# A change to a kernel

A Trainium2 kernel in raw Bass. Each change is traced through the code before it is run; then its result is given, and at the end why.

## The inputs

From the reference program:

~~~python
kernel_name = 'mk_gnn_preln_d2_gnn_r8_3a7a0c'
~~~

The reference program's inputs, by name, type and shape:

~~~text
x: float32 [6250, 512]
src: int32 [100000]
dst: int32 [100000]
edge_attr_4: float32 [100000, 4]
edge_attr_8: float32 [100000, 8]
L0_gnn_W_self: float32 [512, 512]
L0_gnn_b_self: float32 [512]
L0_gnn_W_neigh: float32 [512, 512]
L0_gnn_gamma: float32 [512]
L0_gnn_beta: float32 [512]
L0_gnn_alpha: float32 []
L1_gnn_W_up0: float32 [128, 128]
L1_gnn_W_up1: float32 [128, 128]
L1_gnn_W_mlp1: float32 [8, 64]
L1_gnn_W_mlp2: float32 [64, 64]
L1_gnn_W_mlp3: float32 [64, 64]
L1_gnn_W_mlp4: float32 [64, 512]
L1_gnn_W_out0: float32 [256, 128]
L1_gnn_W_out1: float32 [256, 128]
~~~

## The kernel

This version passes the check below. Parts that the changes do not touch are left out, as marked.

~~~python
import math
from contextlib import ExitStack
import numpy as np
import concourse.bass as bass
from concourse import mybir
F32 = mybir.dt.float32
F32R = mybir.dt.float32r
I32 = mybir.dt.int32
ALU = mybir.AluOpType
ACT = mybir.ActivationFunctionType
AX = mybir.AxisListType
P = 128
N_NODES, D = 6250, 512
N_EDGES = 100000
KC = D // P
NT = -(-N_NODES // P)
NP = NT * P
WINDOW_ROWS = NP + P
TJ = 4
GE = TJ * P
NG = -(-N_EDGES // GE)
MUL = 128
HID = 64
BASIS = 8
HALF = GE // 2
LN_EPS = 1e-5
SILU_2MOM = 1.679177
AVG_NEIGHBORS = 10.0
AW = D + 1
NW = NG // 2
B_SLOTS, B_LAG = 4, 5
# ... lines 32 to 49 stand in the diff
            return ctx.enter_context(nc.sbuf_tensor(name, shape, dt))
        def sem(name):
            return ctx.enter_context(nc.semaphore(name))
        def carve(arena, sizes):
            views, at = [], 0
            for shape in sizes:
                n = math.prod(shape)
                v = arena[:, at:at + n]
                if len(shape) == 2:
                    v = v.rearrange("p (a b) -> p a b", a=shape[0])
                if len(shape) == 3:
                    v = v.rearrange("p (a b c) -> p a b c", a=shape[0], b=shape[1])
                views.append(v)
                at += n
            assert at <= arena.shape[1], (at, arena.shape)
            return views
        big = sb("big", [P, NT * D])
# ... lines 67 to 77 left out
        more_f, zero_f, prefix_f, from_start, from_end, bound_row = [
            v[0:1, :] for v in carve(net, [(NG,)] * 6)]
        alpha_bc = sb("alpha_bc", [P, 1])
        eps_t = sb("eps_t", [P, 1])
        ident = sb("ident", [P, P])
        iota_n = sb("iota_n", [P, P])
        window_start = sb("window_start", [P, NT])
# ... lines 85 to 94 stand in the diff
        rstd = sb("rstd", [P, 2, 1])
        shift = sb("shift", [P, 2, 1])
        stats2 = sb("stats2", [P, 2, 6])
        mean_var2 = sb("mean_var2", [P, 2, 2])
        std2 = sb("std2", [P, 2, 1])
        rstd2 = sb("rstd2", [P, 2, 1])
# ... lines 101 to 106 left out
        rows_alone = sb("rows_alone", [P, B_SLOTS - 2, TJ * D])
        hn_t, res_t, dst_r, dst_c, start_c = carve(
            rows_alone[:, :, :].rearrange("p a b -> p (a b)"), [(2, D), (2, D), (2 * GE,), (NG * TJ,), (NG,)])
        dst_r_i, dst_c_i, start_bc = dst_r[0:GP, :].bitcast(I32), dst_c.bitcast(I32), start_c.bitcast(I32)
        up_t = rows_alone[:, 0, 0:2 * D].rearrange("p (a b) -> p a b", a=2)
        zero = lo[:, 0:2, :].rearrange("p a n -> p (a n)")[:, 0:AW].bitcast(F32)
# ... lines 113 to 129 stand in the diff
        s_held = sem("s_waits_held")
        s_wn = sem("s_w_neigh_in")
        s_w = sem("s_weights_in")
        s_dst = sem("s_dst_rows_in")
# ... lines 134 to 136 left out
        s_meta_made = sem("s_meta_made")
        s_meta_out = sem("s_meta_out")
# ... lines 139 to 146 left out
        def hold(eng):
            eng.sem_inc(s_held, 1)
        class Chain:
            def __init__(self, eng, s, base=0):
                self.eng, self.s, self.base, self.n = eng, s, base, 0
            def link(self, ins):
                self.n += 1
                ins.then_inc(self.s, 1)
                self.eng.wait_ge(self.s, self.base + self.n)
# ... lines 156 to 164 left out
        def has(n, back=0, least=0):
# ... lines 166 to 180 left out
        class EdgeSemsB:
            def __init__(self, name, slots):
# ... lines 183 to 191 left out
                self.staged = sem(f"{name}_staged")
                self.stage_free = sem(f"{name}_stage_free")
                self.added = sem(f"{name}_added")
# ... lines 195 to 215 left out
        class EdgeSemsD:
            def __init__(self, name, slots):
                self.slots = slots
                self.bufs = min(2, slots)
                self.hidden_in = [sem(f"{name}_hidden_in{s}") for s in range(slots)]
                self.idx_in = [sem(f"{name}_idx_in{s}") for s in range(slots)]
                self.rows_in = [sem(f"{name}_rows_in{s}") for s in range(slots)]
                self.relw = sem(f"{name}_rel_window")
# ... lines 224 to 230 stand in the diff
                self.T_copied = sem(f"{name}_sum_transposed_copied")
                self.o = sem(f"{name}_output_maps")
                self.staged = sem(f"{name}_staged")
                self.stage_free = sem(f"{name}_stage_free")
                self.added = sem(f"{name}_added")
        dm = EdgeSemsD("d", D_SLOTS)
        dx = EdgeSemsD("dx", 1)
        s_dw = sem("d_weights_in")
        s_attr = sem("d_edge_attributes_in")
        s_dst_d = sem("d_dst_columns_in")
        s_rel_d = sem("d_rel_chain")
        s_dw_scaled = sem("d_weights_scaled")
        def general_pass(eng, x, step):
# ... lines 244 to 246 left out
            with eng.If(any_more > 0):
                first = eng.value_load(meta_row[0:1, first_at:first_at + 1], min_val=0, max_val=NG - 1)
                span = eng.value_load(meta_row[0:1, span_at:span_at + 1], min_val=1, max_val=NG)
# ... lines 250 to 260 left out
        def _(sp):
            sp.dma_start(dst_r_i[:, :], dst_rows).then_inc(s_dst, 16)
            def move_a(n, s, r):
                if has(n, 2):
                    sp.wait_ge(a_res, n - 1)
                if has(n):
                    sp.dma_start(xt[:, s, :], x[bass.ds(n * P, P), :]).then_inc(a_x_in[s], 16)
                if has(n, 2):
                    sp.dma_start(resid[bass.ds((n - 2) * P, P), :], res_t[:, s, :]).then_inc(a_res_out[s], 16)
                if has(n, 4):
                    sp.wait_ge(a_hn, n - 3)
                    sp.dma_start(table0[bass.ds((n - 4) * P, P), :], hn_t[:, s, :]).then_inc(a_hn_out[s], 16)
                if isinstance(n, int) and n == 1:
                    sp.dma_start(wn_sb, w_neigh.rearrange("(c p) n -> p c n", p=P)).then_inc(s_wn, 16)
                    sp.dma_start(dst_c_i[:, :], dst_cols).then_inc(s_dst_cols, 16)
                    load_first()
                if isinstance(n, int) and n == 3:
                    load_rest()
# ... lines 279 to 284 stand in the diff
                sp.dma_start(w2_sb, w_mlp2).then_inc(s_w, 16)
                sp.dma_start(w3_sb, w_mlp3).then_inc(s_w, 16)
                sp.dma_start(alpha_bc[:, :], alpha).then_inc(s_w, 16)
# ... lines 288 to 295 stand in the diff
                sp.wait_ge(out_sems[0], (NT + 1) // 2 * 16)
                sp.wait_ge(out_sems[1], NT // 2 * 16)
            rounds(sp, move_a, NT + 4)
# ... lines 299 to 301 left out
            def idx_b(x_, g, i, s, k):
                sp.wait_ge(x_.hi, k * TJ + 1)
                sp.dma_start(src_idx[s][:, :], src_g[bass.ds(g, 1), :, :].rearrange("a p j -> (a p) j")
                             ).then_inc(x_.idx_in[s], 16)
# ... lines 306 to 335 left out
            def move_c(n, s, r):
                if has(n):
                    if has(n, 2):
                        sp.wait_ge(c_var, n - 1)
                    sp.dma_start(acc_t[:, s, :], acc0[bass.ds(n * P, P), :]).then_inc(c_acc_in[s], 16)
                if has(n, 4):
                    sp.wait_ge(c_x2, n - 3)
                if has(n, 2):
                    sp.dma_start(res_c[:, s, :], resid[bass.ds((n - 2) * P, P), :]).then_inc(c_res_in[s], 16)
                if has(n, 4):
                    sp.dma_start(out[bass.ds((n - 4) * P, P), :], x2_t[:, s, :]).then_inc(c_x2_out[s], 16)
                if has(n, 5):
                    sp.wait_ge(c_upc, n - 4)
                    sp.dma_start(table1[bass.ds((n - 5) * P, P), :], up_t[:, 1 - s, :]).then_inc(c_up_out[1 - s], 16)
            rounds(sp, move_c, NT + 5)
            landed(c_x2_out)
# ... lines 352 to 359 stand in the diff
            sp.dma_start(wout_sb[:, 2:4, :], w_out1.rearrange("(c p) n -> p c n", p=P)).then_inc(s_dw, 16)
            def inputs_d(x_, g, s, k):
                sp.wait_ge(x_.prod, k * TJ + 1)
                sp.dma_start(src_idx[s][:, :], src_g[bass.ds(g, 1), :, :].rearrange("a p j -> (a p) j")
                             ).then_inc(x_.idx_in[s], 16)
                sp.wait_ge(x_.prod, k * TJ + TJ)
                sp.dma_start(h3_in[:, s, :], hidden[bass.ds(g, 1), :, :].rearrange("a p n -> (a p) n")
# ... lines 367 to 369 left out
            sp.dma_start(attr, attr_cols).then_inc(s_attr, 16)
            with sp.Fori(1, NG // D_SLOTS) as i:
                for s in range(D_SLOTS):
                    k = i * D_SLOTS + s
                    inputs_d(dm, k, s, k)
            barrier(sp, 5)
            general_pass(sp, dx, lambda x_, g, w, k: inputs_d(x_, g, 0, k))
        @block.gpsimd
        def _(pool):
            nc.gpsimd.memset(ident[:, :], 0.0).then_inc(s_pool_const, 1)
            nc.gpsimd.memset(ones[:, :].bitcast(F32), 1.0)
# ... lines 381 to 386 stand in the diff
                           allow_small_or_imprecise_dtypes=True)
            nc.gpsimd.iota(from_end, pattern=[[-1, NG]], base=NG, channel_multiplier=0,
                           allow_small_or_imprecise_dtypes=True)
            pool.wait_ge(s_pool_const, 1)
            nc.gpsimd.affine_select(out=ident[:, :], in_=ident[:, :], compare_op=ALU.not_equal, fill=1.0,
                                    base=0, pattern=[[-1, P]], channel_multiplier=1).then_inc(s_const, 1)
            pool.wait_ge(s_zeroed, 1)
            with pool.Fori(0, NT) as t:
                pool.wait_ge(a_h, t + 1)
                hold(pool)
                pool.dma_start(acc0[bass.ds(t * P, P), :], zero).then_inc(s_zero, 16)
            pool.dma_start(acc0[NP:WINDOW_ROWS, :], zero).then_inc(s_zero, 16)
            pool.dma_start(out[NP:WINDOW_ROWS, :], zero[:, 0:D]).then_inc(s_zero, 16)
            pool.wait_ge(s_zero, 16 * (WINDOW_ROWS // P + 1))
            barrier(pool, 1)
            def gather_waits(x_, i, s, k, rows_free, per_step):
                pool.wait_ge(x_.idx_in[s], (i + 1) * 16)
                pool.wait_ge(rows_free, (k + 1) * per_step)
                hold(pool)
            def gather_tile(x_, table, s, j):
                nc.gpsimd.indirect_dma_start(
                    rows[s][:, j * D:(j + 1) * D], None, table,
                    bass.IndirectOffsetOnAxis(ap=src_idx[s][:, j:j + 1], axis=0)).then_inc(x_.rows_in[s], 16)
            def add_window(x_, target, stage, g, s, k, first=False):
                row = pool.value_load(meta_row[0:1, bass.ds(g + START, 1)], min_val=0, max_val=N_NODES - 1)
                pool.wait_ge(x_.staged, k + 1 + x_.bufs)
                if first:
                    hold(pool)
                else:
                    pool.wait_ge(x_.added, k * 16)
                    pool.sem_inc(x_.stage_free, 1)
                pool.dma_start(target[bass.ds(row, P), :], stage[:, s, :], accum_op=ALU.add
                               ).then_inc(x_.added, 16)
            def add_window_alone(x_, target, stage, g, w, k):
                row0 = pool.value_load(meta_row[0:1, bass.ds(g + START, 1)], min_val=0, max_val=N_NODES - 1)
                row = nc.s_assert_within(row0 + w * P, 0, WINDOW_ROWS - P)
                pool.wait_ge(x_.staged, k + 1 + x_.bufs)
                hold(pool)
                pool.dma_start(target[bass.ds(row, P), :], stage[:, 0, :], accum_op=ALU.add
                               ).then_inc(x_.added, 16)
                pool.wait_ge(x_.added, (k + 1) * 16)
                pool.sem_inc(x_.stage_free, 1)
# ... lines 429 to 434 left out
            pool.sem_inc(bm.stage_free, bm.bufs)
            pool.sem_inc(bx.stage_free, bx.bufs)
            def step_b(i, s):
                k = i * B_SLOTS + s
                known = isinstance(k, int)
# ... lines 440 to 442 left out
                gather_waits(bm, i, s, k, bm.lo, TJ)
# ... lines 444 to 448 left out
            pool.wait_ge(bm.added, NW * 16)
            barrier(pool, 2)
            def general_b(x_, g, w, k):
                gather_waits(x_, k, 0, k, x_.lo, TJ)
# ... lines 453 to 458 left out
            def affine_c(n, s, r):
                pool.wait_ge(c_y, n + 1)
                nc.gpsimd.tensor_tensor(y_t[:, s, :], y_t[:, s, :], gamma_bc, ALU.mult).then_inc(c_affine, 1)
                pool.wait_ge(c_affine, n * 2 + 1)
                nc.gpsimd.tensor_tensor(y_t[:, s, :], y_t[:, s, :], beta_bc, ALU.add).then_inc(c_affine, 1)
# ... lines 464 to 506 stand in the diff
            def a_step(n, s, r):
                if has(n):
                    act.wait_ge(a_var, n + 1)
# ... lines 510 to 516 left out
                if has(n, 1):
# ... lines 518 to 520 left out
                    nc.scalar.activation(h_t[:, 1 - s, :], psum[:, 1 - s, :], ACT.Copy).then_inc(a_Tc, 1)
                if has(n, 2):
# ... lines 523 to 525 left out
                    nc.scalar.activation(hn_t[:, s, :], psum[:, 2 + s, :], ACT.Copy).then_inc(a_hn, 1)
            rounds(act, a_step, NT + 2)
            barrier(act, 1)
            act.sem_inc(bm.staged, bm.bufs)
            act.sem_inc(bx.staged, bx.bufs)
            act.sem_inc(bm.hi, TJ * bm.slots)
            act.sem_inc(bx.hi, TJ * bx.slots)
# ... lines 533 to 585 left out
            def c_step(n, s, r):
# ... lines 587 to 602 left out
                if has(n, 2):
                    act.wait_ge(c_T, n - 1)
                    nc.scalar.activation(h2T_t[:, s, :], psum[:, s, :], ACT.Copy).then_inc(c_Tc, 1)
                if has(n, 3):
# ... lines 607 to 609 left out
                    nc.scalar.activation(up_t[:, 1 - s, :], psum[:, 3 - s, :], ACT.Copy).then_inc(c_upc, 1)
            rounds(act, c_step, NT + 3)
            barrier(act, 4)
            for x_ in (dm, dx):
                act.sem_inc(x_.x_copied, 1)
                act.sem_inc(x_.y_copied, 1)
                act.sem_inc(x_.T_copied, 1)
# ... lines 617 to 626 stand in the diff
                act.wait_ge(x_.o, w + 1)
                nc.scalar.activation(sumT_sb, flat[:, 6 * D:8 * D], ACT.Copy).then_inc(x_.T_copied, 1)
            def copy_o(x_, w, s):
                act.wait_ge(x_.o, w + 2)
                act.wait_ge(x_.stage_free, w + 1)
                nc.scalar.activation(o_sb[:, s, 0:MUL], psum[:, 6, 0:MUL], ACT.Copy)
                nc.scalar.activation(o_sb[:, s, MUL:4 * MUL].rearrange("p (v m) -> p m v", m=3),
# ... lines 634 to 640 stand in the diff
                for s in range(2):
# ... lines 642 to 648 stand in the diff
        @block.vector
        def _(dve):
# ... lines 651 to 676 stand in the diff
                    dve.wait_ge(a_x_in[s], (r + 1) * 16)
                    chain.link(nc.vector.bn_stats(stats[:, s, :], xt[:, s, :]))
                    hold(dve)
                    nc.vector.bn_aggr(mean_var[:, s, :], stats[:, s, :]).then_inc(a_var, 1)
                    dve.wait_ge(a_std, n + 1)
                    chain.link(nc.vector.reciprocal(rstd[:, s, :], std[:, s, :]))
                    nc.vector.tensor_scalar(shift[:, s, :], mean_var[:, s, 0:1], rstd[:, s, :], -1.0,
                                            ALU.mult, ALU.mult).then_inc(a_shift, 1)
                if has(n, 1):
                    dve.wait_ge(a_Tc, n)
                    nc.vector.tensor_copy(big[:, bass.ds((n - 1) * D, D)], h_t[:, 1 - s, :]).then_inc(a_kept, 1)
                if has(n):
# ... lines 689 to 691 left out
                    nc.vector.tensor_tensor(res_t[:, s, :], xt[:, s, :], ht[:, s, :], ALU.add).then_inc(a_res, 1)
# ... lines 693 to 761 left out
            def c_step(n, s, r):
# ... lines 763 to 780 left out
                if behind:
# ... lines 782 to 786 left out
                    nc.vector.tensor_tensor(x2_t[:, s, :], y, res_c[:, s, :], ALU.add).then_inc(c_x2, 1)
                if here:
                    dve.wait_ge(c_chain_in, n * 5 + 2)
                    nc.vector.scalar_tensor_tensor(
                        h0_t[:, s, :], acc_t[:, s, 0:D], rdeg[:, s, :], self_part[:, bass.ds(n * D, D)],
                        ALU.mult, ALU.add).then_inc(c_chain_in, 1)
# ... lines 793 to 812 left out
                if behind:
                    dve.wait_ge(c_chain_out, m * 4 + 4)
                    nc.vector.tensor_scalar(shift2[:, s, :], mean_var2[:, s, 0:1], rstd2[:, s, :], -1.0,
                                            ALU.mult, ALU.mult).then_inc(c_shift2, 1)
                if here:
                    dve.wait_ge(c_chain_in, n * 5 + 5)
                    nc.vector.tensor_scalar(shift[:, s, :], mean_var[:, s, 0:1], rstd[:, s, :], -1.0,
# ... lines 820 to 835 stand in the diff
            nc.vector.tensor_scalar(w4_sb[:, 3 * MUL:], w4_sb[:, 3 * MUL:], silu_scale / math.sqrt(3.0),
                                    None, ALU.mult)
            nc.vector.tensor_scalar(wout_sb[:, :, :], wout_sb[:, :, :], (2 * MUL) ** -0.5 / AVG_NEIGHBORS,
                                    None, ALU.mult).then_inc(s_dw_scaled, 1)
            for x_ in (dm, dx):
                dve.sem_inc(x_.prod, TJ * x_.slots)
# ... lines 842 to 845 left out
            def products(x_, s, k, j):
                T = k * TJ + j
                u = prod[:, s % x_.bufs * TJ + j, :]
                row = rows[s][:, j * D:(j + 1) * D]
                w = psum[:, j, :]
                dve.wait_ge(x_.weights, T + 1)
                nc.vector.tensor_tensor(u.rearrange("p (a c) -> p a c", a=2)[:, :, 0:MUL],
                                        w[:, 0:2 * MUL].rearrange("p (a c) -> p a c", a=2),
                                        row[:, 0:MUL].unsqueeze(1).to_broadcast([P, 2, MUL]), ALU.mult)
                nc.vector.tensor_tensor(
                    u.rearrange("p (a m c) -> p a m c", a=2, m=4)[:, :, 1:4, :],
# ... lines 857 to 879 stand in the diff
                for j in range(TJ):
                    select_y(sel_any[:, j, :, :], rel_w[:, j:j + 1], attr[:, bass.ds((g * TJ + j) * 4, 4)], P)
                dve.wait_ge(x_.rows_in[0], (k + 1) * 16 * TJ)
                for j in range(TJ):
                    products(x_, 0, k, j)
            general_pass(dve, dx, general_d)
        @block.tensor
        def _(pe):
            pe.wait_ge(s_const, 1)
            pe.wait_ge(s_wn, 16)
            def a_step(n, s, r):
                if has(n):
                    pe.wait_ge(a_h, n + 1)
                    for c in range(KC):
                        last = nc.tensor.transpose(psum[:, s, c * P:(c + 1) * P], ht[:, s, c * P:(c + 1) * P],
                                                   ident[:, :])
                    last.then_inc(a_T, 1)
                if has(n, 1):
# ... lines 898 to 900 left out
                    for c in range(KC):
                        last = nc.tensor.matmul(psum[:, 3 - s, :], h_t[:, 1 - s, c * P:(c + 1) * P],
                                                wn_sb[:, c, :], start=(c == 0), stop=(c == KC - 1))
                    last.then_inc(a_mm, 1)
            rounds(pe, a_step, NT + 1)
            barrier(pe, 1)
            pe.sem_inc(bm.summed, bm.slots)
            pe.sem_inc(bx.summed, bx.slots)
            def b_step(x_, s, k, bank, w, parts, first=True, last=True):
                pe.wait_ge(x_.sel, k + 1)
                if first:
                    pe.wait_ge(x_.staged, w + 1)
                for j in range(TJ):
# ... lines 914 to 919 left out
                    done = nc.tensor.matmul(psum[:, 2 * bank + 1, 0:2], sel_j, ones[:, :], start=start, stop=stop)
                done.then_inc(x_.summed, 1)
            def self_product(i):
                pe.wait_ge(b_hT, i + 1)
                for c in range(KC):
                    last = nc.tensor.matmul(psum[:, 4, :], hT_b[:, 0, c * P:(c + 1) * P], ws_sb[:, c, :],
                                            start=(c == 0), stop=(c == KC - 1))
                last.then_inc(b_self_mm, 1)
            def net(n, g, s, r, known=None):
# ... lines 929 to 936 left out
                nc.tensor.matmul(psum[:, 5 + n, 0:HALF], w, h, start=True, stop=True).then_inc(net_layer[n], 1)
# ... lines 938 to 955 left out
            def c_step(n, s, r):
# ... lines 957 to 959 left out
                for m in range(3):
                    last = nc.tensor.transpose(psum[:, s, (m + 1) * P:(m + 2) * P], h[:, MUL + m::3], ident[:, :])
                last.then_inc(c_T, 1)
# ... lines 963 to 965 left out
                for m in range(4):
                    last = nc.tensor.matmul(psum[:, 2 + s, m * MUL:(m + 1) * MUL], h2T_t[:, s, m * P:(m + 1) * P],
                                            w_up[:, min(m, 1), :], start=True, stop=True)
                last.then_inc(c_up, 1)
            rounds(pe, c_step, NT)
# ... lines 971 to 978 stand in the diff
                if i2 == 0:
                    pe.wait_ge(x_.hidden_in[s], (i + 1) * 16)
                for a in range(2):
                    T = k * TJ + 2 * i2 + a
                    pe.wait_ge(x_.prod, T + 1 - TJ + TJ * x_.slots)
# ... lines 984 to 992 stand in the diff
                        pe.wait_ge(x_.x_copied, w + 1)
                    done = nc.tensor.matmul(psum[side, 4, :], sel_y[:, b, 0, :], prod[:, b, 0:D],
                                            start=first, stop=final, skip_group_check=True)
                    if final:
                        done.then_inc(x_.sum_x, 1)
                if first:
                    pe.wait_ge(x_.y_copied, w + 1)
                for m in range(3):
                    for a, b, side in tiles:
                        to = psum[side, 5, :].rearrange("p (c v) -> p c v", c=4)[:, m::3 - m, :]
                        u = prod[:, b, D:].rearrange("p (c v) -> p c v", c=4)[:, 0::1 + m, :][:, 0:2, :]
                        done = nc.tensor.matmul(to, sel_y[:, b, 1 + m, :], u, start=first and m == 0,
                                                stop=final and m == 2, skip_group_check=True)
                        if m == 2:
                            done.then_inc(x_.tile[a], 1)
            def sum_any(x_, k, j):
                T = k * TJ + j
                pe.wait_ge(x_.prod, T + 1 + TJ * x_.slots)
                if j == 0:
                    pe.wait_ge(x_.x_copied, k + 1)
# ... lines 1013 to 1026 stand in the diff
                pe.wait_ge(x_.staged, w + x_.bufs)
                for c in range(8):
                    last = nc.tensor.transpose(psum[:, 6 + c // 4, (c % 4) * P:(c % 4 + 1) * P],
                                               sum_sb[:, c * P:(c + 1) * P], ident[:, :])
                last.then_inc(x_.T, 1)
            def output_maps(x_, w):
                pe.wait_ge(x_.T_copied, w + 2)
                for m in range(4):
                    for c in range(2):
                        at = ((0, 7), (4, 1), (5, 2), (6, 3))[m][c]
                        last = nc.tensor.matmul(psum[:, 6, m * MUL:(m + 1) * MUL],
                                                sumT_sb[:, at * P:(at + 1) * P],
                                                wout_sb[:, 2 * min(m, 1) + c, :], start=(c == 0), stop=(c == 1))
                last.then_inc(x_.o, 1)
            def d_step(i, s, known=None):
                k = i * D_SLOTS + s
                i1, s1 = (i, s + 1) if s + 1 < D_SLOTS else (i + 1, 0)
                w = i * 2 + s // 2
# ... lines 1045 to 1056 stand in the diff
                d_step(0, s, known=s)
            with pe.Fori(1, NG // D_SLOTS - 1) as i:
                for s in range(D_SLOTS):
# ... lines 1060 to 1066 stand in the diff
                for i2 in range(2):
                    edge_weights(x_, k, 0, k, i2)
                for j in range(TJ):
                    sum_any(x_, k, j)
# ... lines 1071 to 1073 left out
def kernel(x, src, dst, edge_attr_4, edge_attr_8, L0_gnn_W_self, L0_gnn_b_self, L0_gnn_W_neigh, L0_gnn_gamma,
# ... lines 1075 to 1084 left out
    def columns(v):
        return np.ascontiguousarray(v.reshape(NG, TJ, P, -1).transpose(2, 0, 1, 3).reshape(P, -1))
    def block_diagonal(w):
        w = a(w)
        both = np.zeros((2 * w.shape[0], 2 * w.shape[1]), w.dtype)
        both[:w.shape[0], :w.shape[1]] = w
# ... lines 1091 to 1097 stand in the diff
    ins = {
        "x": x_pad,
        "src_g": np.ascontiguousarray(by_units(src_p).reshape(NG, TJ, P).transpose(0, 2, 1)),
        "dst_rows": dst_p.reshape(GP, 2 * GE),
# ... lines 1102 to 1121 left out
~~~

## The check

Each version is built for the chip and then run in the instruction-level simulator with its race detector on. The run must end, and the outputs must be finite and agree with the reference within bounds. A version can fail by a data race, a semaphore race, a deadlock, NaN or inf, wrong values, a read of memory that it has not written, or a refusal by the build. The simulator fills memory that was never written with NaN and refuses most reads of bytes that still belong to an earlier tile. The race detector takes semaphore waits and drains, with what follows from them, as order. Queue order serves between TensorE's matmuls and transposes, except in the row-tile case below; on another engine it does not order a compute instruction's write after an earlier compute instruction's read, whatever the distance. It also counts as data races, when nothing orders them, two engines on one PSUM bank and 32-partition quadrant, reads included; two matmuls from different row tiles of one tiling mode into one bank and quadrant; and two Pool instructions in which different Q7 cores both read or both write the same 16 partitions, the cores being counted from each operand's start partition. A wait on an engine's compute instruction covers its earlier compute instructions. Most reads of SBUF or PSUM bytes last written under another tensor's name are refused, padding included.

## Change 1, to the kernel above

~~~diff
--- before.py
+++ after.py
@@ -32,18 +32,20 @@
 D_SLOTS = 4
 ADD_LAG = 9
 STORE_LAG = 7
-SIDE = P // 2
+SIDES = 4
+SIDE = P // SIDES
 DEAD = -1.0e6
 assert NG % B_SLOTS == 0 and NG == NT * B_SLOTS and NG % D_SLOTS == 0 and NG % 2 == 0 and NT % 2 == 1
 GP = NG // 2
-DEAD_TILES = [(t, t // 8 * 8 + t // 2 % 2 * 4 + t % 2 * 2 + t // 4 % 2) for t in range(N_EDGES // P, NG * TJ)]
+DEAD_TILES = [(t, t // 8 * 8 + t % 2 * 4 + t % 8 // 2) for t in range(N_EDGES // P, NG * TJ)]
 def gnn_kernel(nc, x, src_g, dst_rows, dst_cols, attr_cols, feat_g, w_self, w_neigh, b_self, gamma, beta,
                alpha, w_up0, w_up1, w_mlp1, w_mlp2, w_mlp3, w_mlp4, w_out0, w_out1, out):
     table0 = nc.dram_tensor("table0", (NP, D), F32, kind="Internal").ap()
     table1 = nc.dram_tensor("table1", (NP, D), F32, kind="Internal").ap()
     resid = nc.dram_tensor("resid", (NP, D), F32, kind="Internal").ap()
     acc0 = nc.dram_tensor("acc0", (WINDOW_ROWS, AW), F32, kind="Internal").ap()
-    meta = nc.dram_tensor("meta", (5, NG), I32, kind="Internal").ap()
+    meta = nc.dram_tensor("meta", (3, NG), I32, kind="Internal").ap()
+    sides = nc.dram_tensor("sides", (SIDES, NW), I32, kind="Internal").ap()
     hidden = nc.dram_tensor("hidden", (NG, P, HALF), F32, kind="Internal").ap()
     with ExitStack() as ctx:
         def sb(name, shape, dt=F32):
@@ -85,10 +87,10 @@
         rel = sb("rel", [P, NG * TJ])
         rel_w = sb("rel_w", [P, TJ])
         src_idx = [sb(f"src_idx{s}", [P, TJ], I32) for s in range(B_SLOTS)]
-        meta_row = sb("meta_row", [1, 7 * NG + 6], I32)
-        START, START_SIDE = 0, (2 * NG, 3 * NG)
-        MORE, BEFORE, TOTAL, FIRST, SPAN = NG, 5 * NG, 7 * NG, 7 * NG + 1, 7 * NG + 2
-        MORE_D, BEFORE_D, TOTAL_D, FIRST_D, SPAN_D = 4 * NG, 6 * NG, 7 * NG + 3, 7 * NG + 4, 7 * NG + 5
+        meta_row = sb("meta_row", [1, 5 * NG + 6], I32)
+        START = 0
+        MORE, BEFORE, TOTAL, FIRST, SPAN = NG, 3 * NG, 5 * NG, 5 * NG + 1, 5 * NG + 2
+        MORE_D, BEFORE_D, TOTAL_D, FIRST_D, SPAN_D = 2 * NG, 4 * NG, 5 * NG + 3, 5 * NG + 4, 5 * NG + 5
         stats = sb("stats", [P, 2, 6])
         mean_var = sb("mean_var", [P, 2, 2])
         std = sb("std", [P, 2, 1])
@@ -113,17 +115,21 @@
         rows = [rows_alone[:, 0, :], rows_alone[:, 1, :], rows_in_work[:, 0, :], rows_in_work[:, 1, :]]
         acc_t, res_c, h0_t, y_t, neg_t, x2_t, h2_t, h2T_t = carve(
             work, [(2, AW), (2, D), (2, D), (2, D), (1, D), (2, D), (2, D), (2, D)])
-        (prod, sel_y, h3_in, sum_sb, sumT_sb, o_sb, attr, w4_sb, wout_sb, rel_d, rel_x, dst_d, start_d) = carve(
-            big, [(2 * TJ, 8 * MUL), (2 * TJ, 4, SIDE), (D_SLOTS, HALF), (8 * MUL,), (8 * MUL,), (2, D), (NG * TJ * 4,),
-                  (D,), (4, MUL), (NG * TJ,), (NG * TJ,), (NG * TJ,), (2 * NG,)])
-        sel_any = sel_y.rearrange("p a b c -> p (a b c)").rearrange("p (j c n) -> p j c n", j=TJ, c=4)
-        dst_d_i, start_d_i = dst_d.bitcast(I32), start_d.bitcast(I32)
-        low = sb("low", [GP, 2], I32)
-        high = sb("high", [GP, 4], I32)
+        (prod, sel_any, h3_in, sum_sb, sumT_sb, o_sb, attr, w4_sb, wout_sb, rel_d, rel_x, dst_d, start_d, place, at_w,
+         at_side, start_w) = carve(
+            big, [(2 * TJ, 8 * MUL), (TJ, 4, P), (D_SLOTS, HALF), (8 * MUL,), (8 * MUL,), (2, D), (NG * TJ * 4,),
+                  (D,), (4, MUL), (NG * TJ,), (NG * TJ,), (NG * TJ,), (NG * 2,), (2, P), (NW,), (NW,), (NG,)])
+        sel_y = sel_any.rearrange("p j c n -> p (j c n)")[:, 0:2 * TJ * 4 * SIDE].rearrange(
+            "p (b c n) -> p b c n", b=2 * TJ, c=4)
+        dst_d_i, start_d_i, at_side_i, start_w_i = [v.bitcast(I32) for v in (dst_d, start_d, at_side, start_w)]
+        low = sb("low", [GP, SIDES], I32)
+        high = sb("high", [GP, 2 * SIDES], I32)
+        reach = sb("reach", [GP, 2 * SIDES], I32)
+        low_pair = sb("low_pair", [GP, 1], I32)
         top = sb("top", [GP, 2], I32)
-        span = sb("span", [GP, 4], I32)
         wide = sb("wide", [GP, 2], I32)
-        meta_t = sb("meta_t", [GP, 5, 2], I32)
+        meta_t = sb("meta_t", [GP, 3, 2], I32)
+        lane = sb("lane", [P, 1])
         psum = ctx.enter_context(nc.psum_tensor("psum", [P, 8, D], F32))
         flat = psum[:, :, :].rearrange("p b n -> p (b n)")
         s_bar = sem("s_barrier")
@@ -224,7 +230,8 @@
                 self.weights = sem(f"{name}_edge_weights")
                 self.prod = sem(f"{name}_products")
                 self.sum_x = sem(f"{name}_first_sums")
-                self.tile = [sem(f"{name}_tile_summed{a}") for a in range(2)]
+                self.tile = [sem(f"{name}_side_summed{a}") for a in range(SIDES)]
+                self.place = sem(f"{name}_place_made")
                 self.x_copied = sem(f"{name}_first_sums_copied")
                 self.y_copied = sem(f"{name}_other_sums_copied")
                 self.T = sem(f"{name}_sum_transposed")
@@ -279,6 +286,7 @@
             def load_first():
                 sp.wait_ge(s_meta_made, 1)
                 sp.dma_start(meta.rearrange("r (p c) -> p r c", c=2), meta_t[:, :, :]).then_inc(s_meta_out, 16)
+                sp.dma_start(sides.rearrange("a p -> p a"), low[:, :]).then_inc(s_meta_out, 16)
             def load_rest():
                 sp.dma_start(bias_bc[:, :], b_self).then_inc(s_w, 16)
                 sp.dma_start(w1_sb[0:2 * BASIS, :], w_mlp1).then_inc(s_w, 16)
@@ -288,8 +296,8 @@
                 sp.dma_start(w_up[:, 0, :], w_up0).then_inc(s_w, 16)
                 sp.dma_start(w_up[:, 1, :], w_up1).then_inc(s_w, 16)
                 sp.dma_start(ws_sb, w_self.rearrange("(c p) n -> p c n", p=P)).then_inc(s_w, 16)
-                sp.wait_ge(s_meta_out, 16)
-                sp.dma_start(meta_row[0:1, 0:5 * NG], meta.rearrange("(a r) g -> a (r g)", a=1)
+                sp.wait_ge(s_meta_out, 32)
+                sp.dma_start(meta_row[0:1, 0:3 * NG], meta.rearrange("(a r) g -> a (r g)", a=1)
                              ).then_inc(s_meta_in, 16)
                 sp.dma_start(start_bc[:, :], meta[0, :].partition_broadcast(P)).then_inc(s_meta_in, 16)
             def landed(out_sems):
@@ -352,8 +360,10 @@
             landed(c_up_out)
             barrier(sp, 4)
             sp.dma_start(dst_d_i, dst_cols).then_inc(s_dst_d, 16)
-            for a, at in enumerate(START_SIDE):
-                sp.dma_start(start_d_i[:, a * NG:(a + 1) * NG], meta[at // NG, :].partition_broadcast(P)
+            sp.dma_start(start_d_i, sides.rearrange("a w -> (a w)").partition_broadcast(P)).then_inc(s_dst_d, 16)
+            sp.dma_start(start_w_i, meta[0, :].partition_broadcast(P)).then_inc(s_dst_d, 16)
+            for a in range(SIDES):
+                sp.dma_start(at_side_i[a * SIDE:(a + 1) * SIDE, :], sides[a, :].partition_broadcast(SIDE)
                              ).then_inc(s_dst_d, 16)
             sp.dma_start(w4_sb, w_mlp4).then_inc(s_dw, 16)
             sp.dma_start(wout_sb[:, 0:2, :], w_out0.rearrange("(c p) n -> p c n", p=P)).then_inc(s_dw, 16)
@@ -381,6 +391,9 @@
             nc.gpsimd.memset(eps_t[:, :], LN_EPS)
             nc.gpsimd.iota(iota_n[:, :], pattern=[[1, P]], base=0, channel_multiplier=0,
                            allow_small_or_imprecise_dtypes=True)
+            for a in range(SIDES):
+                nc.gpsimd.iota(lane[a * SIDE:(a + 1) * SIDE, :], pattern=[[0, 1]], base=0, channel_multiplier=1,
+                               allow_small_or_imprecise_dtypes=True)
             nc.gpsimd.iota(window_start[:, :], pattern=[[P, NT]], base=0, channel_multiplier=0,
                            allow_small_or_imprecise_dtypes=True)
             nc.gpsimd.iota(from_start, pattern=[[1, NG]], base=1, channel_multiplier=0,
@@ -464,43 +477,41 @@
             rounds(pool, affine_c, NT)
             barrier(pool, 4)
             pool.sem_inc(dm.stage_free, dm.bufs)
-            pool.sem_inc(dx.stage_free, dx.bufs)
-            def add_side(a, w, s2, first=False):
-                at = w * 2 + START_SIDE[a]
-                row = pool.value_load(meta_row[0:1, bass.ds(at, 1)], min_val=0, max_val=N_NODES - 1)
-                if a == 0:
-                    pool.wait_ge(dm.staged, w + 1 + dm.bufs)
-                if first:
-                    hold(pool)
-                else:
-                    pool.wait_ge(dm.added, (w * 2 + a) * 16)
-                    if a == 0:
-                        pool.sem_inc(dm.stage_free, 1)
-                pool.dma_start(out[bass.ds(row, SIDE), :], o_sb[a * SIDE:(a + 1) * SIDE, s2, :], accum_op=ALU.add
-                               ).then_inc(dm.added, 16)
             def step_d(i, s):
                 k = i * D_SLOTS + s
                 known = isinstance(k, int)
                 gather_waits(dm, i, s, k, dm.prod, TJ)
                 for j in range(TJ):
                     gather_tile(dm, table1, s, j)
-                a, back = (0, ADD_LAG) if s % 2 == 1 else (1, ADD_LAG + 1)
-                if not (known and k < back):
-                    add_side(a, i * 2 + (s - back) // 2, (s - back) // 2 % 2, first=known and k == ADD_LAG)
+                if s % 2 == 1 and not (known and k < ADD_LAG):
+                    w = i * 2 + (s - ADD_LAG) // 2
+                    add_window(dm, out, o_sb, k - ADD_LAG, (s - ADD_LAG) // 2 % 2, w, first=known and k == ADD_LAG)
             steps_ahead(ADD_LAG // 4 + 1, step_d)
-            for k in range(NG, NG + ADD_LAG + 2):
-                a, back = (0, ADD_LAG) if k % 2 == 1 else (1, ADD_LAG + 1)
-                w = (k - back) // 2
-                if w < NW:
-                    add_side(a, w, w % 2)
-            pool.wait_ge(dm.added, 2 * NW * 16)
+            for k in range(NG + 1, NG + ADD_LAG, 2):
+                w = (k - ADD_LAG) // 2
+                add_window(dm, out, o_sb, 2 * w, w % 2, w)
+            pool.wait_ge(dm.added, NW * 16)
             barrier(pool, 5)
+            row_reg = pool.alloc_register("row_before")
+            pool.reg_mov(row_reg, NP)
+            def add_before(k):
+                row = pool.snap(row_reg, min_val=0, max_val=WINDOW_ROWS - P)
+                pool.wait_ge(dx.staged, k + dx.bufs)
+                hold(pool)
+                pool.dma_start(out[bass.ds(row, P), :], o_sb[:, 0, :], accum_op=ALU.add).then_inc(dx.added, 16)
+                pool.wait_ge(dx.added, (k + 1) * 16)
+                pool.sem_inc(dx.stage_free, 1)
             def general_d(x_, g, w, k):
-                gather_waits(x_, k, 0, k, x_.prod, TJ)
+                pool.wait_ge(x_.idx_in[0], (k + 1) * 16)
                 for j in range(TJ):
+                    pool.wait_ge(x_.prod, k * TJ + j + 1)
+                    hold(pool)
                     gather_tile(x_, table1, 0, j)
-                add_window_alone(x_, out, o_sb, g, w, k)
+                add_before(k)
+                row0 = pool.value_load(meta_row[0:1, bass.ds(g + START, 1)], min_val=0, max_val=N_NODES - 1)
+                pool.reg_mov(row_reg, nc.s_assert_within(row0 + w * P, 0, WINDOW_ROWS - P))
             general_pass(pool, dx, general_d)
+            add_before(pool.value_load(meta_row[0:1, TOTAL_D:TOTAL_D + 1], min_val=0, max_val=NG * NT))
         @block.scalar
         def _(act):
             act.wait_ge(s_const, 1)
@@ -617,10 +628,10 @@
                 act.sem_inc(x_.staged, x_.bufs)
             def copy_sums(x_, w, per_pair):
                 act.wait_ge(x_.T, w + 1)
-                act.wait_ge(x_.sum_x, 2 * w + 2)
+                act.wait_ge(x_.sum_x, SIDES * (w + 1))
                 nc.scalar.activation(sum_sb[:, 0:D], psum[:, 4, :], ACT.Copy).then_inc(x_.x_copied, 1)
-                for a in range(2):
-                    act.wait_ge(x_.tile[a], w * per_pair + per_pair + 2 * x_.bufs)
+                for a in range(SIDES):
+                    act.wait_ge(x_.tile[a], w * per_pair + per_pair + x_.bufs)
                 nc.scalar.activation(sum_sb[:, D:], psum[:, 5, :], ACT.Copy).then_inc(x_.y_copied, 1)
             def copy_T(x_, w):
                 act.wait_ge(x_.T, w + 2)
@@ -634,7 +645,7 @@
                                      psum[:, 6, MUL:4 * MUL].rearrange("p (m v) -> p m v", m=3),
                                      ACT.Copy).then_inc(x_.staged, 1)
             def pair_d(w, s):
-                copy_sums(dm, w, 4)
+                copy_sums(dm, w, 2)
                 copy_T(dm, w)
                 copy_o(dm, w, s)
             with act.Fori(0, NW // 2) as i:
@@ -642,7 +653,7 @@
                     pair_d(i * 2 + s, s)
             barrier(act, 5)
             def general_d(x_, g, w, k):
-                copy_sums(x_, k, 2)
+                copy_sums(x_, k, 1)
                 copy_T(x_, k)
                 copy_o(x_, k, 0)
             general_pass(act, dx, general_d)
@@ -651,26 +662,27 @@
             setup = Chain(dve, s_setup)
             nc.vector.memset(zero, 0.0).then_inc(s_zeroed, 1)
             dve.wait_ge(s_dst, 16)
-            setup.link(nc.vector.tensor_reduce(low[:, :], dst_r_i[:, :].rearrange("p (c e) -> p c e", c=2),
+            setup.link(nc.vector.tensor_reduce(low[:, :], dst_r_i[:, :].rearrange("p (a e) -> p a e", a=SIDES),
                                                AX.X, ALU.min))
-            setup.link(nc.vector.tensor_reduce(high[:, :], dst_r_i[:, :].rearrange("p (c e) -> p c e", c=4),
+            setup.link(nc.vector.tensor_reduce(high[:, :], dst_r_i[:, :].rearrange("p (b e) -> p b e", b=2 * SIDES),
                                                AX.X, ALU.max))
-            first_of = [low[:, a:a + 1].to_broadcast([GP, 2]) for a in range(2)]
-            setup.link(nc.vector.tensor_tensor(meta_t[:, 0, :], first_of[0], first_of[1], ALU.min))
-            for a in range(2):
-                setup.link(nc.vector.tensor_tensor(meta_t[:, 2 + a, :], first_of[a], first_of[a], ALU.min))
-                setup.link(nc.vector.tensor_tensor(span[:, 2 * a:2 * a + 2], high[:, 2 * a:2 * a + 2],
-                                                   first_of[a], ALU.subtract))
-            setup.link(nc.vector.tensor_tensor(top[:, :], high[:, 0:2], high[:, 2:4], ALU.max))
+            setup.link(nc.vector.tensor_reduce(low_pair[:, :], low[:, :], AX.X, ALU.min))
+            setup.link(nc.vector.tensor_copy(meta_t[:, 0, :], low_pair[:, :].to_broadcast([GP, 2])))
+            setup.link(nc.vector.tensor_tensor(reach[:, :].rearrange("p (a u) -> p a u", u=2),
+                                               high[:, :].rearrange("p (a u) -> p a u", u=2),
+                                               low[:, :].unsqueeze(2).to_broadcast([GP, SIDES, 2]), ALU.subtract))
+            setup.link(nc.vector.tensor_reduce(top[:, :], high[:, :].rearrange("p (a u) -> p u a", u=2), AX.X, ALU.max))
+            setup.link(nc.vector.tensor_reduce(wide[:, :], reach[:, :].rearrange("p (a u) -> p u a", u=2),
+                                               AX.X, ALU.max))
             setup.link(nc.vector.tensor_tensor(top[:, :], top[:, :], meta_t[:, 0, :], ALU.subtract))
             setup.link(nc.vector.tensor_scalar(meta_t[:, 1, :], top[:, :], int(math.log2(P)), None,
                                                ALU.arith_shift_right))
-            setup.link(nc.vector.tensor_tensor(wide[:, :], span[:, 0:2], span[:, 2:4], ALU.max))
             setup.link(nc.vector.tensor_scalar(wide[:, :], wide[:, :], int(math.log2(SIDE)), None,
                                                ALU.arith_shift_right))
+            setup.link(nc.vector.tensor_tensor(wide[:, :], wide[:, :], meta_t[:, 1, :], ALU.add))
             setup.link(nc.vector.tensor_scalar(wide[:, :], wide[:, :], 1.0, None, ALU.min))
             setup.link(nc.vector.tensor_scalar(top[:, :], meta_t[:, 1, :], 1.0, None, ALU.add))
-            nc.vector.tensor_tensor(meta_t[:, 4, :], top[:, :], wide[:, :], ALU.mult).then_inc(s_meta_made, 1)
+            nc.vector.tensor_tensor(meta_t[:, 2, :], top[:, :], wide[:, :], ALU.mult).then_inc(s_meta_made, 1)
             def a_step(n, s, r):
                 if has(n):
                     chain = Chain(dve, a_chain, n * 2)
@@ -820,16 +832,19 @@
                                             ALU.mult, ALU.mult).then_inc(c_shift, 1)
             rounds(dve, c_step, NT + 2)
             barrier(dve, 4)
-            dve.wait_ge(s_dst_d, 3 * 16)
+            dve.wait_ge(s_dst_d, (3 + SIDES) * 16)
             rel_chain = Chain(dve, s_rel_d)
-            starts = start_d_i.rearrange("p (a w t) -> p w a t", a=2, t=2)[:, :, :, 0]
             rel_chain.link(nc.vector.tensor_tensor(
-                rel_d.rearrange("p (w x a) -> p w x a", x=TJ, a=2),
-                dst_d_i.rearrange("p (w x a) -> p w x a", x=TJ, a=2),
-                starts.unsqueeze(2).to_broadcast([P, NW, TJ, 2]), ALU.subtract))
+                rel_d.rearrange("p (w u a) -> p w u a", u=2, a=SIDES),
+                dst_d_i.rearrange("p (w u a) -> p w u a", u=2, a=SIDES),
+                start_d_i.rearrange("p (a w) -> p w a", a=SIDES).unsqueeze(2).to_broadcast([P, NW, 2, SIDES]),
+                ALU.subtract))
             kill_pads(rel_d, rel_chain.link)
             rel_chain.link(nc.vector.tensor_scalar(rel_x, rel_d, float(SIDE), DEAD, ALU.is_lt, ALU.mult))
+            rel_chain.link(nc.vector.scalar_tensor_tensor(rel_x, rel[:, :], float(P), rel_x, ALU.is_lt, ALU.mult))
             rel_chain.link(nc.vector.tensor_tensor(rel_x, rel_x, rel[:, :], ALU.add))
+            rel_chain.link(nc.vector.tensor_tensor(at_w, at_side_i, start_w_i[:, 0::2], ALU.subtract))
+            rel_chain.link(nc.vector.tensor_scalar(at_w, at_w, lane[:, :], None, ALU.add))
             dve.wait_ge(s_dw, 3 * 16)
             silu_scale = SILU_2MOM * HID ** -0.5
             nc.vector.tensor_scalar(w4_sb[:, 0:3 * MUL], w4_sb[:, 0:3 * MUL], silu_scale, None, ALU.mult)
@@ -857,23 +872,31 @@
                     w[:, 2 * MUL:].rearrange("p (a c) -> p a c", a=2).unsqueeze(2).to_broadcast([P, 2, 3, MUL]),
                     row[:, MUL:].rearrange("p (m c) -> p m c", m=3).unsqueeze(1).to_broadcast([P, 2, 3, MUL]),
                     ALU.mult).then_inc(x_.prod, 1)
-            def d_step(i, s):
+            def d_step(i, s, first=False):
                 k = i * D_SLOTS + s
                 for j in range(TJ):
                     col = k * TJ + j
-                    dve.wait_ge(dm.tile[j % 2], k * 2 + j // 2 + 1)
+                    dve.wait_ge(dm.tile[j], k + 1)
                     select_y(sel_y[:, s % 2 * TJ + j, :, :], rel_d[:, bass.ds(col, 1)], attr[:, bass.ds(col * 4, 4)],
                              SIDE)
                     if j == 0:
                         dve.wait_ge(dm.rows_in[s], (i + 1) * 16 * TJ)
                     products(dm, s, k, j)
-            with dve.Fori(0, NG // D_SLOTS) as i:
+                if s % 2 == 1:
+                    w = i * 2 + s // 2
+                    if not first:
+                        dve.wait_ge(dm.T, w)
+                    nc.vector.tensor_scalar(place[:, s // 2, :], iota_n[:, :], at_w[:, bass.ds(w, 1)], None,
+                                            ALU.is_equal).then_inc(dm.place, 1)
+            for s in range(D_SLOTS):
+                d_step(0, s, first=True)
+            with dve.Fori(1, NG // D_SLOTS) as i:
                 for s in range(D_SLOTS):
                     d_step(i, s)
             barrier(dve, 5)
             def general_d(x_, g, w, k):
-                for a in range(2):
-                    dve.wait_ge(x_.tile[a], k * 2 + 2)
+                for a in range(SIDES):
+                    dve.wait_ge(x_.tile[a], k + 1)
                 nc.vector.tensor_scalar(rel_w[:, :], rel_x[:, bass.ds(g * TJ, TJ)], window_start[:, bass.ds(w, 1)],
                                         None, ALU.subtract).then_inc(x_.relw, 1)
                 dve.wait_ge(x_.relw, k + 1)
@@ -971,8 +994,8 @@
             barrier(pe, 4)
             pe.wait_ge(s_dw_scaled, 1)
             for x_ in (dm, dx):
-                for a in range(2):
-                    pe.sem_inc(x_.tile[a], 2 * x_.bufs)
+                for a in range(SIDES):
+                    pe.sem_inc(x_.tile[a], x_.bufs)
                 pe.sem_inc(x_.T, 1)
                 pe.sem_inc(x_.o, 1)
             def edge_weights(x_, i, s, k, i2):
@@ -984,9 +1007,9 @@
                     part = slice(a * HID, (a + 1) * HID)
                     nc.tensor.matmul(psum[:, 2 * i2 + a, :], h3_in[part, s, i2 * P:(i2 + 1) * P], w4_sb[part, :],
                                      start=True, stop=True).then_inc(x_.weights, 1)
-            def sum_couple(x_, s, k, i2, w, first, final):
-                T = k * TJ + 2 * i2
-                tiles = [(a, s % x_.bufs * TJ + 2 * i2 + a, slice(a * SIDE, (a + 1) * SIDE)) for a in range(2)]
+            def sum_sides(x_, s, k, w, first, final):
+                T = k * TJ
+                tiles = [(a, s % x_.bufs * TJ + a, slice(a * SIDE, (a + 1) * SIDE)) for a in range(SIDES)]
                 for a, b, side in tiles:
                     pe.wait_ge(x_.prod, T + a + 1 + TJ * x_.slots)
                     if first and a == 0:
@@ -1013,14 +1036,22 @@
                     pe.wait_ge(x_.y_copied, k + 1)
                 done = nc.tensor.matmul(psum[:, 4, :], sel_any[:, j, 0, :], prod[:, j, 0:D],
                                         start=(j == 0), stop=(j == TJ - 1), skip_group_check=True)
-                if j >= 2:
-                    done.then_inc(x_.sum_x, 1)
+                done.then_inc(x_.sum_x, 1)
                 for m in range(3):
                     to = psum[:, 5, :].rearrange("p (c v) -> p c v", c=4)[:, m::3 - m, :]
                     u = prod[:, j, D:].rearrange("p (c v) -> p c v", c=4)[:, 0::1 + m, :][:, 0:2, :]
                     done = nc.tensor.matmul(to, sel_any[:, j, 1 + m, :], u, start=(j == 0 and m == 0),
                                             stop=(j == TJ - 1 and m == 2), skip_group_check=True)
-                done.then_inc(x_.tile[j % 2], 1)
+                done.then_inc(x_.tile[j], 1)
+            def place_sums(x_, w, s2):
+                pe.wait_ge(x_.x_copied, w + 2)
+                pe.wait_ge(x_.y_copied, w + 2)
+                pe.wait_ge(x_.staged, w + x_.bufs)
+                pe.wait_ge(x_.place, w + 1)
+                for c in range(8):
+                    last = nc.tensor.matmul(psum[:, 6 + c // 4, (c % 4) * P:(c % 4 + 1) * P],
+                                            sum_sb[:, c * P:(c + 1) * P], place[:, s2, :], start=True, stop=True)
+                last.then_inc(x_.T, 1)
             def transpose_sum(x_, w):
                 pe.wait_ge(x_.x_copied, w + 2)
                 pe.wait_ge(x_.y_copied, w + 2)
@@ -1045,12 +1076,12 @@
                 for i2 in range(2):
                     if known is None or known + 1 < NG:
                         edge_weights(dm, i1, s1, k + 1, i2)
-                    sum_couple(dm, s, k, i2, w, first=(s % 2 == 0 and i2 == 0), final=(s % 2 == 1 and i2 == 1))
                     if i2 == 0 and (known is None or known >= 2):
                         if s % 2 == 0:
-                            transpose_sum(dm, w - 1)
+                            place_sums(dm, w - 1, 1 - s // 2)
                         else:
                             output_maps(dm, w - 1)
+                sum_sides(dm, s, k, w, first=(s % 2 == 0), final=(s % 2 == 1))
             for i2 in range(2):
                 edge_weights(dm, 0, 0, 0, i2)
             for s in range(D_SLOTS):
@@ -1060,7 +1091,7 @@
                     d_step(i, s)
             for s in range(D_SLOTS):
                 d_step(NG // D_SLOTS - 1, s, known=NG - D_SLOTS + s)
-            transpose_sum(dm, NW - 1)
+            place_sums(dm, NW - 1, 1)
             output_maps(dm, NW - 1)
             barrier(pe, 5)
             def general_d(x_, g, w, k):
@@ -1091,7 +1122,7 @@
         both[w.shape[0]:, w.shape[1]:] = w
         return both
     def by_units(v):
-        return np.ascontiguousarray(v.reshape(NW, 2, 2, 2, P, -1).transpose(0, 2, 3, 1, 4, 5)).reshape(v.shape)
+        return np.ascontiguousarray(v.reshape(NW, SIDES, 2, P, -1).transpose(0, 2, 1, 3, 4)).reshape(v.shape)
     x_pad = np.zeros((NP, D), a(x).dtype)
     x_pad[:N_NODES] = a(x)
     src_p, dst_p = edge_pad(src), edge_pad(dst)
~~~

### Trace

1. The hunks in order.
 - Constants: `SIDES = 4`, `SIDE` = 32, a new `DEAD_TILES` map, `meta` with 3 rows, a new DRAM tensor `sides` (4, 98).
 - `meta_row` layout: 5*NG+6 columns.
 - `big` carve: `sel_any`/`sel_y`, `place`, `at_w`, `at_side`, `start_w`. New SBUF: `reach`, `low_pair`, `lane`; `low` and `high` become wider.
 - Semaphores: `tile` becomes four, and `place` is new.
 - SP: stores `sides`, waits `s_meta_out` 32, loads start and side vectors on `s_dst_d`.
 - Pool setup: four `iota`s into 32-partition slices of `lane`.
 - Pool pass D: one `add_window` per pair. The general pass delays its add by one step through `row_reg`.
 - ACT: new counts in `copy_sums`.
 - DVE: setup reductions, `rel_x`, `at_w`, `place`.
 - PE: `sum_sides` (banks 4, 5), `place_sums` (banks 6, 7), `sum_any` increments.
 - Host: `by_units`.

2. Permutation. NG = 196, NW = 98, NT = 49. `v.reshape(NW, SIDES, 2, P, -1)` gives t%8 = 2a+u, and the transpose puts it at 4u+a. `t % 2 * 4 + t % 8 // 2` is 4u+a. For t = 781, t%8 = 5 gives 4+2 = 6, so it closes.

3. Carve of `big`, 25088 columns: 8192+2048+1024+1024+1024+1024+3136+512+512+784+784+784+392+256+98+98+196 = 21888. It fits. `sel_y` uses 8*4*32 = 1024 of the 2048. `meta_row` loses 2*196*4 = 1568 bytes, more than the small tensors add.

4. Metadata. Each row of `dst_rows` holds 1024 edges: 4 sides of 256, 8 tiles of 128. `top[u]` is the maximum over a of `high[2a+u]`, minus the pair's low. `wide` becomes 1 if a reach is 32 or more, or if the window index is above 0. Row 2 of `meta` is (windows)*(wide), and `MORE_D = 2 * NG` reads row 2. Every step before the last is linked by `setup.link`. `low` is stored after `s_meta_made`, whose instruction follows the waits on the chain. Two stores of 16 give the 32 waited for. The store of `sides` has one element per descriptor, about 392 small ones, far below 65,535: slow and legal.

5. Does each edge count exactly once? The main pass takes an edge if `rel_d` < 32, and `place` keeps it if side offset + `rel_d` = `rel` < 128. `rel_x` gets DEAD only for `rel_d` < 32 and `rel` < 128. All other edges stay for the general pass. It closes, with the body of `kill_pads` left out. `s_dst_d` receives dst, start_d, start_w and four side loads: 7*16 = `(3 + SIDES) * 16`.

6. PE sums. `sum_sides` writes `psum[side, 4, :]` at partitions 0, 32, 64 and 96, one quadrant each. PSUM bits are cleared per bank and quadrant, so the four groups are independent. The contraction covers all 128 rows, hence no different row tiles. `tile[a]` starts at 2 and gains 1 per k. DVE waits k+1, which is the sum of k-2, the last user of slot k%2. ACT waits 2w+2+2 for pair w, met after k = 2w+1. `sum_x` gains 4 per pair: `SIDES * (w + 1)`.

7. `place`. The slot is s//2, which is w%2. Writing w waits `dm.T` ≥ w. With base 1, `place_sums(w-2)` brings T to w. The first trip (w = 0, 1) writes fresh slots. PE reads slot 1 for w-1 at s = 0 and slot 0 at s = 2, and slot 1 for w = 97. The matmul `sum_sb` chunk transposed times `place` gives [column, window row], the layout `transpose_sum` gave. Bank 6 is free once `staged` ≥ w+2, that is after `copy_o(w-1)`.

8. Could the new order hang? PE step k issues the weights of k+1, then sums k. `place_sums(w-1)` at k = 2w needs the ACT copy of pair w-1, whose sums ended at k-1, and DVE's place count w from step k-1. `copy_o(w)` needs `stage_free` ≥ w+1, given by the add of w-1 at Pool step 2w+7, which needs products of about 2w+3. Those need weights issued at PE step 2w+2. No cycle appears.

9. Adds. In the loop, k = 9 gives w = 0, slot (1-9)//2%2 = 0; k = 195 gives w = 93. The tail k = 197, 199, 201, 203 gives 94 to 97. Total 98, equal to `NW * 16`.

10. General pass. `add_before(0)` waits `staged` ≥ 1, the base, and adds finite old `o_sb` into rows NP onward, inside WINDOW_ROWS. It raises `stage_free` to 1, which lets `copy_o(0)` go. `add_before(k)` adds step k-1's rows, and the last call covers the total. `tile[j]` has base 1 and one increment per k; DVE waits k+1 and ACT k+2. Counts agree.

11. Pool setup. The order is `iota(iota_n[:, :])` over partitions 0-127, then four of `iota(lane[a * SIDE:(a + 1) * SIDE, :])`, then `iota(window_start[:, :])` over 0-127. Values are 0..31 per slice if the channel counts from the slice's start. DVE reads `lane` long after barriers, so the reader is safe.

12. Are the Pool instructions safe among themselves? The Trainium skill's GPSIMD page says that consecutive Pool instructions are no barrier between Q7 cores, and that a core begins its share of the next one at once. The check counts cores from each operand's start partition. For `iota_n`, core 2 writes partitions 32-47. For `lane[32:64]`, the operand starts at 32, so core 0 writes partitions 32-47. These are different cores, both writing the same 16 partitions. Between the two stands no wait: `pool.wait_ge(s_pool_const, 1)` comes only after the last iota.

13. Does different memory rescue it? `iota_n` and `lane` share no bytes. The stated rule names partitions and counts reads against reads too, which only makes sense as a rule on partitions and not on bytes. The slices a = 1, 2, 3 meet it against `iota_n`, and again against `window_start` afterwards. The memsets of `ones` and `eps_t` before it have the same form if they span the partitions. The printed Pool compute operands in the earlier text started at partition 0 (`v[0:1, :]` or full height), so this conflict is new.

14. Weighing. Slots, counts, space and values close where lines are printed. The one fault found is the group of `lane` iotas starting at partitions 32, 64 and 96, unordered with the full-height Pool writes beside them. It stands at the start of the kernel and does not depend on data. The remaining doubt is whether the detector demands shared bytes. The forecast is a data race in the Pool setup.

Verdict before the run: it fails with a data race (chance of passing: 32 in 100).

### Result

The version was refused by the build.

~~~text
ValueError: Your last dimension for sides ap.ap=[[1, 98], [98, 4]] isn't contiguous! This results in O(n) DMAs for 1 element each. Fix or silence with `dma_start(..., allow_slow_non_contiguous=True)` or `with nc.allow_non_contiguous_dma(reason=...)`, which add [1, 1] padding
  line 306, in _: rounds(sp, move_a, NT + 4)
  line 165, in rounds: step(n, n % 2, n // 2)
  line 283, in move_a: load_first()
  line 289, in load_first: sp.dma_start(sides.rearrange("a p -> p a"), low[:, :]).then_inc(s_meta_out, 16)
~~~

## Trying a fix

The message prints the destination `[[1, 98], [98, 4]]`: 98 pairs of step 1, then 4 sides of step 98. `sides` is (4, 98), so `sides.rearrange("a p -> p a")` in `load_first` scatters each row of `low` one element at a time. Step 4 saw this and wrongly called it legal. The change's `sides` layout set it off.

A repair must give store and loads contiguous last dimensions. Storage as (98, 4) does so, but `sides[:, a]` would then stride by 4. Hence `at_w` reads `start_d_i[..., a::SIDES]`, already broadcast, and the side loads go.

Step 12's separate fault is mended too: the `lane` iotas start at 32, 64 and 96. One iota from partition 0 yields p; subtracting `a * SIDE` in `at_w` restores the offset.

~~~diff
--- before.py
+++ after.py
@@ -46,5 +46,5 @@
     acc0 = nc.dram_tensor("acc0", (WINDOW_ROWS, AW), F32, kind="Internal").ap()
     meta = nc.dram_tensor("meta", (3, NG), I32, kind="Internal").ap()
-    sides = nc.dram_tensor("sides", (SIDES, NW), I32, kind="Internal").ap()
+    sides = nc.dram_tensor("sides", (NW, SIDES), I32, kind="Internal").ap()
     hidden = nc.dram_tensor("hidden", (NG, P, HALF), F32, kind="Internal").ap()
     with ExitStack() as ctx:
@@ -117,10 +117,10 @@
             work, [(2, AW), (2, D), (2, D), (2, D), (1, D), (2, D), (2, D), (2, D)])
         (prod, sel_any, h3_in, sum_sb, sumT_sb, o_sb, attr, w4_sb, wout_sb, rel_d, rel_x, dst_d, start_d, place, at_w,
-         at_side, start_w) = carve(
+         start_w) = carve(
             big, [(2 * TJ, 8 * MUL), (TJ, 4, P), (D_SLOTS, HALF), (8 * MUL,), (8 * MUL,), (2, D), (NG * TJ * 4,),
-                  (D,), (4, MUL), (NG * TJ,), (NG * TJ,), (NG * TJ,), (NG * 2,), (2, P), (NW,), (NW,), (NG,)])
+                  (D,), (4, MUL), (NG * TJ,), (NG * TJ,), (NG * TJ,), (NG * 2,), (2, P), (NW,), (NG,)])
         sel_y = sel_any.rearrange("p j c n -> p (j c n)")[:, 0:2 * TJ * 4 * SIDE].rearrange(
             "p (b c n) -> p b c n", b=2 * TJ, c=4)
-        dst_d_i, start_d_i, at_side_i, start_w_i = [v.bitcast(I32) for v in (dst_d, start_d, at_side, start_w)]
+        dst_d_i, start_d_i, start_w_i = [v.bitcast(I32) for v in (dst_d, start_d, start_w)]
         low = sb("low", [GP, SIDES], I32)
         high = sb("high", [GP, 2 * SIDES], I32)
@@ -287,5 +287,5 @@
                 sp.wait_ge(s_meta_made, 1)
                 sp.dma_start(meta.rearrange("r (p c) -> p r c", c=2), meta_t[:, :, :]).then_inc(s_meta_out, 16)
-                sp.dma_start(sides.rearrange("a p -> p a"), low[:, :]).then_inc(s_meta_out, 16)
+                sp.dma_start(sides, low[:, :]).then_inc(s_meta_out, 16)
             def load_rest():
                 sp.dma_start(bias_bc[:, :], b_self).then_inc(s_w, 16)
@@ -361,9 +361,6 @@
             barrier(sp, 4)
             sp.dma_start(dst_d_i, dst_cols).then_inc(s_dst_d, 16)
-            sp.dma_start(start_d_i, sides.rearrange("a w -> (a w)").partition_broadcast(P)).then_inc(s_dst_d, 16)
+            sp.dma_start(start_d_i, sides.rearrange("w a -> (w a)").partition_broadcast(P)).then_inc(s_dst_d, 16)
             sp.dma_start(start_w_i, meta[0, :].partition_broadcast(P)).then_inc(s_dst_d, 16)
-            for a in range(SIDES):
-                sp.dma_start(at_side_i[a * SIDE:(a + 1) * SIDE, :], sides[a, :].partition_broadcast(SIDE)
-                             ).then_inc(s_dst_d, 16)
             sp.dma_start(w4_sb, w_mlp4).then_inc(s_dw, 16)
             sp.dma_start(wout_sb[:, 0:2, :], w_out0.rearrange("(c p) n -> p c n", p=P)).then_inc(s_dw, 16)
@@ -392,7 +389,6 @@
             nc.gpsimd.iota(iota_n[:, :], pattern=[[1, P]], base=0, channel_multiplier=0,
                            allow_small_or_imprecise_dtypes=True)
-            for a in range(SIDES):
-                nc.gpsimd.iota(lane[a * SIDE:(a + 1) * SIDE, :], pattern=[[0, 1]], base=0, channel_multiplier=1,
-                               allow_small_or_imprecise_dtypes=True)
+            nc.gpsimd.iota(lane[:, :], pattern=[[0, 1]], base=0, channel_multiplier=1,
+                           allow_small_or_imprecise_dtypes=True)
             nc.gpsimd.iota(window_start[:, :], pattern=[[P, NT]], base=0, channel_multiplier=0,
                            allow_small_or_imprecise_dtypes=True)
@@ -833,10 +829,10 @@
             rounds(dve, c_step, NT + 2)
             barrier(dve, 4)
-            dve.wait_ge(s_dst_d, (3 + SIDES) * 16)
+            dve.wait_ge(s_dst_d, 3 * 16)
             rel_chain = Chain(dve, s_rel_d)
             rel_chain.link(nc.vector.tensor_tensor(
                 rel_d.rearrange("p (w u a) -> p w u a", u=2, a=SIDES),
                 dst_d_i.rearrange("p (w u a) -> p w u a", u=2, a=SIDES),
-                start_d_i.rearrange("p (a w) -> p w a", a=SIDES).unsqueeze(2).to_broadcast([P, NW, 2, SIDES]),
+                start_d_i.rearrange("p (w a) -> p w a", a=SIDES).unsqueeze(2).to_broadcast([P, NW, 2, SIDES]),
                 ALU.subtract))
             kill_pads(rel_d, rel_chain.link)
@@ -844,5 +840,9 @@
             rel_chain.link(nc.vector.scalar_tensor_tensor(rel_x, rel[:, :], float(P), rel_x, ALU.is_lt, ALU.mult))
             rel_chain.link(nc.vector.tensor_tensor(rel_x, rel_x, rel[:, :], ALU.add))
-            rel_chain.link(nc.vector.tensor_tensor(at_w, at_side_i, start_w_i[:, 0::2], ALU.subtract))
+            for a in range(SIDES):
+                side = slice(a * SIDE, (a + 1) * SIDE)
+                rel_chain.link(nc.vector.scalar_tensor_tensor(
+                    at_w[side, :], start_d_i[side, a::SIDES], float(a * SIDE), start_w_i[side, 0::2],
+                    ALU.subtract, ALU.subtract))
             rel_chain.link(nc.vector.tensor_scalar(at_w, at_w, lane[:, :], None, ALU.add))
             dve.wait_ge(s_dw, 3 * 16)
~~~

Each row of `low` now lands as four adjacent integers, and `start_d_i` reads all 392 in memory order. Three loads give the 48 that DVE waits for. The four `at_w` writes share a quadrant with their inputs and are linked before `lane` is added. Every `lane` partition now belongs to the same Pool core as in `iota_n`. The remaining risks are mixed integer and float operands in `scalar_tensor_tensor`, and faults in the unrun `row_reg` code. Chance of passing: 72 in 100.

The patched version passed the check.

The run confirms that the contiguous layout of `sides` builds and that the rewritten readers agree with the reference; nothing ran on a chip. The patch cures the refusal and keeps the change's design. It gives up the four side loads for four DVE instructions in place of one. The `lane` hunk was not run alone, so its fault is not proven. Rows doubled to two columns, like `meta`, were another place to mend. The message also offers to allow the strided store as it is, so contiguous last dimensions were not, as written above, something every repair must give.

## Why change 1 failed

The rule comes from the message: in a raw Bass kernel like this one, `dma_start` refuses a last dimension that is not contiguous unless the call, or an enclosing `nc.allow_non_contiguous_dma`, allows it. The Trainium skill's DMA page gives the cost behind it, one descriptor per element for a strided last dimension. Before the change the side starts were rows of `meta`, stored through `"r (p c) -> p r c"`, whose innermost `c` has step 1; that kept the store legal.

On a chip. The build refuses this version, so no program exists and nothing reaches a chip.

The trace in hindsight. Step 4 went wrong where it closed the store as "slow and legal": it tested only the 65,535 limit and assumed that inefficiency is never a refusal. The neighbouring `meta` view keeps `c` innermost, so the contrast was there to be questioned as a builder check.

Steps 12 to 14 forecast a race of the `lane` iotas. The hazard of two cores on the same 16 partitions is real on trn2, with cores counted from the operand's start partition. The verdict named the wrong kind of failure: the build stopped before any run could report a race, and the patched version mends both places at once, so the forecast race is neither shown nor refuted. Step 13's inference that the rule needs no shared bytes is likewise not run.

Step 8's figure can be recounted: the add of pair w-1 is issued at k = 2w+7, where the Pool waits for count (2w+8)*4 on `dm.prod`. With the base of 16 that means products through step 2w+3, so its figure stands.

To carry over. When a change to a raw Bass kernel adds a `dma_start` on a rearranged or strided view, write out its step and count pairs: a last dimension that is not contiguous is refused by this builder unless the call or an enclosing `nc.allow_non_contiguous_dma` allows it; here 392 elements were enough.
